# A change to a kernel

A Trainium2 kernel in raw Bass. Each change is traced through the code before it is run; then its result is given, and at the end why.

## The inputs

From the reference program:

~~~python
kernel_name = 'mk_pixart_seq_d4_seqx_r4_d05e4d'
~~~

The reference program's inputs, by name, type and shape:

~~~text
x: float32 [2, 1024, 256]
ctx_1024: float32 [2, 64, 256]
cond_1024: float32 [2, 256]
L0_xcond_Wq: float32 [256, 256]
L0_xcond_bq: float32 [256]
L0_xcond_Wkv: float32 [256, 512]
L0_xcond_bkv: float32 [512]
L0_xcond_Wp: float32 [256, 256]
L0_xcond_bp: float32 [256]
L0_xcond_Wss_q: float32 [256, 512]
L0_xcond_bss_q: float32 [512]
L0_xcond_Wss_kv: float32 [256, 512]
L0_xcond_bss_kv: float32 [512]
L1_xcond_ln_gamma: float32 [256]
L1_xcond_ln_beta: float32 [256]
L1_xcond_Wq: float32 [256, 256]
L1_xcond_Wk: float32 [256, 256]
L1_xcond_Wv: float32 [256, 256]
L1_xcond_router_W: float32 [768, 3]
L1_xcond_router_b: float32 [3]
L1_xcond_e_w1: float32 [3, 768, 512]
L1_xcond_e_b1: float32 [3, 512]
L1_xcond_e_w2: float32 [3, 512, 256]
L1_xcond_e_b2: float32 [3, 256]
L1_xcond_gate_w1: float32 [768, 256]
L1_xcond_gate_b1: float32 [256]
L1_xcond_gate_w2: float32 [256, 256]
L1_xcond_gate_b2: float32 [256]
L1_xcond_out_w: float32 [256, 256]
L1_xcond_out_b: float32 [256]
L2_xcond_W_mod: float32 [256, 1536]
L2_xcond_b_mod: float32 [1536]
L2_xcond_W_qkv: float32 [256, 768]
L2_xcond_b_qkv: float32 [768]
L2_xcond_W_proj: float32 [256, 256]
L2_xcond_b_proj: float32 [256]
L2_xcond_W_qc: float32 [256, 256]
L2_xcond_b_qc: float32 [256]
L2_xcond_W_kvc: float32 [256, 512]
L2_xcond_b_kvc: float32 [512]
L2_xcond_W_cproj: float32 [256, 256]
L2_xcond_b_cproj: float32 [256]
L2_xcond_W_mlp1: float32 [256, 1024]
L2_xcond_b_mlp1: float32 [1024]
L2_xcond_W_mlp2: float32 [1024, 256]
L2_xcond_b_mlp2: float32 [256]
L3_xcond_w_ada: float32 [256, 2304]
L3_xcond_b_ada: float32 [2304]
L3_xcond_w_qkv: float32 [256, 768]
L3_xcond_b_qkv: float32 [768]
L3_xcond_w_so: float32 [256, 256]
L3_xcond_b_so: float32 [256]
L3_xcond_w_q: float32 [256, 256]
L3_xcond_b_q: float32 [256]
L3_xcond_w_kv: float32 [256, 512]
L3_xcond_b_kv: float32 [512]
L3_xcond_w_co: float32 [256, 256]
L3_xcond_b_co: float32 [256]
L3_xcond_w_m1: float32 [256, 2048]
L3_xcond_b_m1: float32 [2048]
L3_xcond_w_m2: float32 [1024, 256]
L3_xcond_b_m2: float32 [256]
~~~

## The kernel

This version passes the check below. Parts that the changes do not touch are left out, as marked.

~~~python
from contextlib import ExitStack
import numpy as np
import concourse.bass as bass
import concourse.mybir as mybir
F32 = mybir.dt.float32
F32R = mybir.dt.float32r
ALU = mybir.AluOpType
ACT = mybir.ActivationFunctionType
X = mybir.AxisListType.X
P = 128
D = 256
KC = D // P
B = 2
L = 1024
T = L // P
NB = 2
TB = T // NB
BLK = TB * P
H = 16
HD = D // H
HC = P // HD
S = 64
# ... lines 23 to 48 left out
N_LN, N_Q, N_RES, N_CA = 8, 3, 8, 3
# ... lines 50 to 52 left out
N_RING = N_SCORE + N_SPREAD
# ... lines 54 to 56 left out
N_UNIT = T * KC
def build(nc, out, g):
    es = ExitStack()
    with es:
        base = (nc.sbuf_base + 63) // 64 * 64
        top = [base]
        def at(name, shape, dt, offset):
            return nc.alloc_sbuf_tensor_at(name, shape, dt, offset=offset)
# ... lines 65 to 73 left out
        def sem(name):
            return es.enter_context(nc.semaphore(name))
        ident = keep("ident", [P, P])
        head_mask = keep("head_mask", [P, HC])
        ones_ctx = keep("ones_ctx", [P, 32])
# ... lines 79 to 89 left out
        kT2 = keep("kT2", [P, 3, KC, B, S])
        v_ctx2 = keep("v_ctx2", [P, B, 3, HC, 32])
        kw2 = keep("kw2", [P, KC, B, S])
        N_VW = E * RH + D + E
        vw2 = keep("vw2", [S, B, N_VW])
        rc2 = keep("rc2", [P, B, E])
        mod = keep("mod", [P, N_MC])
        v_ctx = keep("v_ctx", [P, 3, HC, 32])
        kw = keep("kw", [P, KC, S])
        kT = keep("kT", [P, 3, KC, S])
        rc = keep("rc", [P, E])
        x = keep("x", [P, T, D])
        s_sel = at("s_sel", [P, 4, 4, P], F32, top[0])
        hT = keep("hT", [P, NB, KC, BLK])
# ... lines 104 to 107 left out
        mx = keep("mx", [P, 2, H])
# ... lines 109 to 117 left out
        RF = region(48 * 1024)
        assert top[0] <= nc.sbuf_usable_end, (top[0], nc.sbuf_usable_end)
        K1 = 1024
        def weights(start, items):
            made, o = [], start
            for name, shape in items:
                made.append(at(name, shape, F32, o))
                o += (int(np.prod(shape[1:])) * 4 + 31) // 32 * 32
            return made, o
        (wq0, wp0, w1, wg1, wr, w2, wg2, wout, wv2, wqk2), e0 = weights(RA, [
            ("wq0", [P, KC, D]), ("wp0", [P, KC, D]), ("w1", [P, E, KC, RH]), ("wg1", [P, KC, D]),
# ... lines 129 to 131 left out
        (wproj, wqc, wcp, wm1, wm2, wqkv3, wso, wq3, wco), e1 = weights(RC1, [
            ("wproj", [P, KC, D]), ("wqc", [P, KC, D]), ("wcp", [P, KC, D]), ("wm1", [P, KC, HID]),
            ("wm2", [P, NC_HID, D]), ("wqkv3", [P, KC, 3 * D]), ("wso", [P, KC, D]), ("wq3", [P, KC, D]),
            ("wco", [P, KC, D])])
        assert e1 <= RC2
        (w3a, w3b), e2 = weights(RC2, [("w3a", [P, KC, 2 * HID]), ("w3b", [P, NC_HID, D])])
        assert e2 <= RF
        (s_ss_q, s_ss_kv, s_mod, s_ada, s_kv0, s_q1, s_k1, s_v1, s_ev, s_an, s_gev, s_gan, s_rev, s_ran, s_kvc, s_kv3,
         s_rows, s_ctx, s_xh, s_ctxT, s_k1T, s_wqT, s_vT, s_crep, s_vb, s_silu, s_st), e3 = weights(RC1, [
# ... lines 141 to 145 left out
             ("s_ctxT", [P, 3, KC, B, 2, S]), ("s_k1T", [P, KC, B * S]), ("s_wqT", [P, KC, D]),
             ("s_vT", [P, KC, B * S]), ("s_crep", [P, KC, B, P]), ("s_vb", [P, 3, D]), ("s_silu", [P, B * KC]),
             ("s_st", [P, 16])])
        assert e3 <= top[0], (e3, top[0])
        xhat = at("xhat", [P, T, D], F32, RF)
        yT = at("yT", [P, NB, KC, BLK], F32, RF)
        taken = at("taken", [P, 2, H * S], F32, RF)
        qT = at("qT", [P, NB, KC, BLK], F32, RF + 8 * K1)
        oT = at("oT", [P, NB, KC, BLK], F32, RF + 8 * K1)
        ring = at("ring", [P, 4, BLK], F32, RF + 16 * K1)
        kblk = at("kblk", [P, KC, HC, S], F32, RF + 16 * K1)
# ... lines 157 to 163 stand in the diff
        p1T = at("p1T", [S, NB, BLK], F32, RC2 + 8 * K1)
        gT = at("gT", [P, NB, KC, BLK], F32, RC2 + 12 * K1)
        g1 = [at("g1_0", [P, KC, BLK], F32, RC2 + 20 * K1), at("g1_1", [P, KC, BLK], F32, RF + 44 * K1)]
        p1 = at("p1", [P, NB, TB, S], F32, RF + 24 * K1)
        pT = at("pT", [E, NB, BLK], F32, RF + 26 * K1)
        p_bc = at("p_bc", [P, NB, E, BLK], F32, RF + 32 * K1)
        rT = [at("rT_0", [P, KC, BLK], F32, RF + 44 * K1), at("rT_1", [P, KC, BLK], F32, RC2 + 20 * K1)]
        qx = at("qx", [P, 4, L], F32R, RA)
        kx = at("kx", [P, 4, L], F32R, RA + 16 * K1)
        dense = [at(n, [P, L], F32R, o) for n, o in (("q_hi", RC2 + 8 * K1), ("q_lo", RA + 32 * K1),
                                                     ("k_hi", RC2), ("k_lo", RC2 + 4 * K1))]
        v2 = at("v2", [P, T, H * VS + HD], F32, RC2 + 12 * K1)
        pt = at("pt", [P, 8, L], F32, RF + 16 * K1)
        accS = at("accS", [P, 2, BLK], F32, RF + 8 * K1)
        mt = at("mt", [P, T, P], F32, RF + 12 * K1)
        v3 = at("v3", [P, T, H, 32], F32, RA)
        kT3 = at("kT3", [P, NB, KC, BLK], F32, RA + 16 * K1)
        ps = es.enter_context(nc.psum_tensor("ps", [P, 8, 512], F32))
        consts_ld, rows_ld, ctx_ld = sem("consts_ld"), sem("rows_ld"), sem("ctx_ld")
        s_mod_ld, s_kv_ld, s_l1_ld, rc1_ld = sem("s_mod_ld"), sem("s_kv_ld"), sem("s_l1_ld"), sem("rc1_ld")
        ra_ld, rc2_ld, out_stored = sem("ra_ld"), sem("rc2_ld"), sem("out_stored")
        x_ld = [sem("x_ld0"), sem("x_ld1")]
        set_pe, set_act, set_dve, set_pool = sem("set_pe"), sem("set_act"), sem("set_dve"), sem("set_pool")
        dve_step, ctx_var, ctx_rstd = sem("dve_step"), sem("ctx_var"), sem("ctx_rstd")
        begun = sem("begun")
        ve_ready, rstd_ready, xhat_ready = sem("ve_ready"), sem("rstd_ready"), sem("xhat_ready")
        ln_turned, hT_ready = sem("ln_turned"), sem("hT_ready")
        q_done, qT_ready = sem("q_done"), sem("qT_ready")
# ... lines 192 to 198 stand in the diff
        lg_done, lg_sub, lg_exp, lg_ready, lg_turned, pT_made = (sem(n) for n in (
            "lg_done", "lg_sub", "lg_exp", "lg_ready", "lg_turned", "pT_made"))
        g1_done, g1_ready, g2_done, gT_ready, pbc_done, pbc_ready = (sem(n) for n in (
            "g1_done", "g1_ready", "g2_done", "gT_ready", "pbc_done", "pbc_ready"))
        mt_clear, ot_turned, passed = sem("mt_clear"), sem("ot_turned"), sem("passed")
        h1_done, h1_act, h1_ready, w2_done, rT_ready = (sem(n) for n in (
            "h1_done", "h1_act", "h1_ready", "w2_done", "rT_ready"))
        h2_done, h2_ready, w22_done = sem("h2_done"), sem("h2_ready"), sem("w22_done")
        h3_done, h3_act, h3_ready, w32_done = sem("h3_done"), sem("h3_act"), sem("h3_ready"), sem("w32_done")
        v_done, v_ready, v2_clear = sem("v_done"), sem("v_ready"), sem("v2_clear")
        ring_ready, ring_read, spread_read, hi_ready = (sem(n) for n in ("ring_ready", "ring_read", "spread_read", "hi_ready"))
        st_ready, pt_ready, pv2_done, acc_read, mt_ready = (sem(n) for n in (
            "st_ready", "pt_ready", "pv2_done", "acc_read", "mt_ready"))
        qk3_done, qk3_ready, v3_done, v3_ready, v3_clear = (sem(n) for n in (
            "qk3_done", "qk3_ready", "v3_done", "v3_ready", "v3_clear"))
        wk_ready, ws_ready, ws_read, wp_exp, wp_turned, wpT_ready, wpv_done, wo_ready = (sem(n) for n in (
# ... lines 215 to 219 left out
        def _(sp):
            sp.dma_start(ident[:, :], g["c_ident"]).then_inc(consts_ld, 16)
            sp.dma_start(head_mask[:, :], g["c_head_mask"]).then_inc(consts_ld, 16)
            sp.dma_start(ones_ctx[:, :], g["c_ones_ctx"]).then_inc(consts_ld, 16)
# ... lines 224 to 246 left out
            for tile, name, a, z in ((vb2, "L2_xcond_b_qkv", 2 * D, 3 * D), (vb3, "L3_xcond_b_qkv", 2 * D, 3 * D),
                                     (rb, "L1_xcond_router_b", 0, E)):
                sp.dma_start(tile[:, :], g[name][a:z].unsqueeze(0).broadcast_to([P, z - a])).then_inc(consts_ld, 16)
            for i, name in enumerate(("L0_xcond_bkv", "L2_xcond_b_kvc", "L3_xcond_b_kv")):
                sp.dma_start(s_vb[:, i, :], g[name][D:2 * D].unsqueeze(0).broadcast_to([P, D])).then_inc(consts_ld, 16)
# ... lines 252 to 265 left out
            def load_ra():
                for tile, name in ((wq0, "L0_xcond_Wq"), (wp0, "L0_xcond_Wp"), (wg2, "L1_xcond_gate_w2"),
# ... lines 268 to 285 left out
            with sp.Fori(0, B) as b:
                xb = g["x"][b, :, :]
                sp.wait_ge(out_stored, b * 64 + 1)
                sp.dma_start(x[:, 0:TB, :], xb[SHIFT:SHIFT + BLK, :].rearrange("(t p) d -> p t d", p=P)).then_inc(x_ld[0], 16)
                sp.dma_start(x[:, TB:T - 1, :], xb[SHIFT + BLK:L - SHIFT, :].rearrange("(t p) d -> p t d", p=P)).then_inc(x_ld[1], 16)
# ... lines 291 to 300 left out
                sp.dma_start(ob[SHIFT:SHIFT + BLK, :].rearrange("(t p) d -> p t d", p=P), x[:, 0:TB, :]).then_inc(out_stored, 16)
                sp.wait_ge(x_final, b * NB + 2)
                sp.dma_start(ob[SHIFT + BLK:L - SHIFT, :].rearrange("(t p) d -> p t d", p=P), x[:, TB:T - 1, :]).then_inc(out_stored, 16)
# ... lines 304 to 308 left out
        def _(pe):
# ... lines 310 to 321 left out
            pe.transpose(ps[:, 0, 0:N_COL], s_rows[0:N_COL, :], ident[0:N_COL, 0:N_COL]).then_inc(set_pe, 1)
# ... lines 323 to 349 left out
            for i in range(KC):
                for j in range(KC):
                    ins = pe.transpose(ps[:, 6, (j * KC + i) * P:(j * KC + i + 1) * P], s_q1[:, i, j * P:(j + 1) * P], ident[:, :])
# ... lines 353 to 379 left out
            for b in range(B):
                for c in range(KC):
                    lhsT = s_vT[:, c, b * S:(b + 1) * S]
                    st_, sp_ = c == 0, c == KC - 1
                    pe.matmul(ps[0:S, 0, D + b * 4:D + b * 4 + E], lhsT, s_rev[:, c, :], start=st_, stop=sp_)
            for b in range(B):
                for c in range(KC):
                    lhsT = s_vT[:, c, b * S:(b + 1) * S]
                    pe.matmul(ps[0:S, 1, b * D:(b + 1) * D], lhsT, s_gev[:, c, :], start=c == 0, stop=c == KC - 1)
            pe.wait_ge(set_dve, 6)
            for b in range(B):
                for e in range(E):
                    for c in range(KC):
                        lhsT = s_vT[:, c, b * S:(b + 1) * S]
                        ins = pe.matmul(ps[0:S, 2 + b * E + e, :], lhsT, s_ev[:, e, c, :], start=c == 0, stop=c == KC - 1)
# ... lines 395 to 397 left out
            with pe.Fori(0, B) as b:
# ... lines 399 to 405 left out
                def residual(i, k, turn, w=None, o_wait=None, src=oT):
                    if not turn:
                        pe.wait_ge(*o_wait)
                        linear(4 * k + 2, w, 0, src[:, k])
                        linear(4 * k + 3, w, 1, src[:, k]).then_inc(y_done, 1)
                    else:
                        pe.wait_ge(yT_ready, b * 2 * N_RES + 2 * i + k + 1)
                        for t in range(TB):
                            for c in range(KC):
                                ins = pe.transpose(ps[:, 4 * k + t // 2, t % 2 * D + c * P:t % 2 * D + (c + 1) * P],
                                                   yT[:, k, c, t * P:(t + 1) * P], ident[:, :])
                        ins.then_inc(y_turned, 1)
                def context_attention(i):
                    u0 = b * N_CA * T + T * i
                    def scores(t):
                        if t % TB == 0:
                            pe.wait_ge(qT_ready, b * 2 * N_Q + 2 * i + t // TB + 1)
                        if t == 0:
                            pe.wait_ge(kblk_ready, b * N_CA + i + 1)
                        if t >= 2:
                            pe.wait_ge(s_read, u0 + t - 1)
                        for c in range(KC):
                            ins = pe.matmul(ps[:, 2 * (t % 2) + c, :], qT[:, t // TB, c, t % TB * P:(t % TB + 1) * P],
                                            kblk[:, c, :, :].rearrange("p h s -> p (h s)"), start=True, stop=True)
# ... lines 430 to 464 stand in the diff
                    ln(0, k)
                for k in range(NB):
# ... lines 467 to 473 stand in the diff
                    ln(1, k)
                for k in range(NB):
                    pe.wait_ge(hT_ready, b * (2 * N_LN + 2) + 2 + k + 1)
                    for t in range(TB):
                        for c in range(KC):
                            ins = pe.matmul(ps[:, 4 * k + 2, t * S:(t + 1) * S], hT[:, k, c, t * P:(t + 1) * P], kw[:, c, :],
                                            start=c == 0, stop=c == KC - 1)
                    ins.then_inc(p1s_done, 1)
                for k in range(NB):
                    pe.wait_ge(p1_ready, b * NB + k + 1)
                    pe.sem_inc(passed, 1)
                    for t in range(TB):
                        ins = pe.transpose(ps[0:S, 4 * k, t * P:(t + 1) * P], p1[:, k, t, :], ident[:, :])
# ... lines 487 to 500 left out
                for k in range(NB):
                    pe.wait_ge(lg_ready, b * NB + k + 1)
                    pe.sem_inc(passed, 1)
                    for t in range(TB):
                        ins = pe.transpose(ps[0:E, 4 * k + 3, t * P:(t + 1) * P], lg[:, k, t, :], ident[:, :])
# ... lines 506 to 542 left out
                for k in range(NB):
                    residual(1, k, True)
# ... lines 545 to 556 left out
                def take(sem, n):
# ... lines 558 to 561 left out
                    read_by[place] = sem, n
# ... lines 563 to 588 left out
                def turn_maxima(p):
                    bank = take_dve()
                    pe.wait_ge(mt_ready, b * NP + p + 1)
                    for t in range(T):
                        ins = pe.transpose(ps[:, bank + t // TB, t % TB * P:(t % TB + 1) * P], mt[:, t, :], ident[:, :])
# ... lines 594 to 613 left out
                def finish(p):
                    bank = take_dve()
                    pe.wait_ge(acc_read, b * NP + p + 1)
                    for j in range(TB):
                        ins = pe.transpose(ps[:, bank, j * P:(j + 1) * P], accS[:, p % 2, j * P:(j + 1) * P], ident[:, :])
# ... lines 619 to 656 left out
                    pe.wait_ge(ring_read, b * N_SCORE + N_SCORE)
                    turn_block(k, xhat).then_inc(ot_turned, 1)
                for k in range(NB):
                    residual(2, k, False, wproj, (hT_ready, b * (2 * N_LN + 2) + 6 + k + 1), hT)
                for k in range(NB):
                    residual(2, k, True)
                for k in range(NB):
                    ln(3, k)
                for k in range(NB):
# ... lines 666 to 672 stand in the diff
                    ln(4, k)
                n0 = b * 2 * NC_HID
                for k in range(NB):
                    pe.wait_ge(hT_ready, b * (2 * N_LN + 2) + 10 + k + 1)
                    if k == 0:
                        pe.wait_ge(hT_ready, b * (2 * N_LN + 2) + 10 + 2)
                    for m in range(NC_HID + 2):
                        n = k * NC_HID + m
# ... lines 681 to 690 left out
                for k in range(NB):
                    residual(4, k, True)
# ... lines 693 to 706 left out
                u0 = b * N_UNIT
                def window_scores(u):
                    t, c = u // KC, u % KC
                    pe.wait_ge(wk_ready, u0 + u + 1)
# ... lines 711 to 713 left out
                    if u >= 2:
                        pe.wait_ge(ws_read, u0 + u - 1)
# ... lines 716 to 719 left out
                def window_turn(u):
                    pe.wait_ge(wp_exp, u0 + u + 1)
                    if u:
                        pe.wait_ge(wpT_ready, u0 + u)
                    for j in range(HC):
                        ins = pe.transpose(ps[:, 4 + j // 4, j % 4 * P:(j % 4 + 1) * P], prob[:, u % 2, j * P:(j + 1) * P], ident[:, :])
                    ins.then_inc(wp_turned, 1)
                def window_values(u):
                    t, c = u // KC, u % KC
                    pe.wait_ge(wpT_ready, u0 + u + 1)
                    if u >= 2:
                        pe.wait_ge(wo_ready, u0 + u - 1)
                    for part in range(2):
                        for odd in range(2):
                            for j in range(4):
                                h = 2 * j + odd
                                lhsT = v3[:, t, HC * c + h, :] if part == 0 else ones_win[:, odd, :]
# ... lines 737 to 747 left out
                        window_turn(u + 1)
                for k in range(NB):
                    residual(5, k, False, wso, (wo_ready, u0 + N_UNIT))
                for k in range(NB):
                    residual(5, k, True)
                for k in range(NB):
                    ln(6, k)
                for k in range(NB):
# ... lines 756 to 762 stand in the diff
                    ln(7, k)
                pe.wait_ge(rc2_ld, b * 32 + 32)
                n0 = b * 2 * NC_HID
                for k in range(NB):
                    pe.wait_ge(hT_ready, b * (2 * N_LN + 2) + 16 + k + 1)
                    if k == 0:
                        pe.wait_ge(hT_ready, b * (2 * N_LN + 2) + 16 + 2)
                    for m in range(NC_HID + 1):
# ... lines 771 to 782 left out
                for k in range(NB):
                    residual(7, k, True)
        @block.scalar
        def _(act):
# ... lines 787 to 790 left out
            for bb in range(B):
                for c in range(KC):
                    col = C_COND + bb * KC + c
                    ins = act.activation(s_crep[:, c, bb, :], colT[:, col:col + 1].broadcast_to([P, P]), ACT.Copy)
            ins.then_inc(set_act, 1)
            act.wait_ge(set_pe, 2)
            for v in (1, 2):
                for c in range(KC):
                    for dup in range(2):
                        ins = act.activation(s_ctxT[:, v, c, :, dup, :], ps[:, 1 + v, c * P:(c + 1) * P].rearrange("p (b s) -> p b s", b=B), ACT.Copy)
            ins.then_inc(set_act, 1)
            act.wait_ge(set_pe, 8)
            for bb in range(B):
                for e in range(E):
                    act.activation(vw2[:, bb, e * RH:(e + 1) * RH], ps[0:S, 2 + bb * E + e, :], ACT.Copy)
                act.activation(vw2[:, bb, MC * P:MC * P + D], ps[0:S, 1, bb * D:(bb + 1) * D], ACT.Copy)
            act.wait_ge(set_dve, 7)
            for bb in range(B):
                ins = act.activation(vw2[:, bb, MC * P + D:MC * P + D + E], ps[0:S, 0, D + bb * 4:D + bb * 4 + E], ACT.Copy)
            ins.then_inc(set_act, 1)
            with act.Fori(0, B) as b:
                act.wait_ge(begun, b + 1)
                def ln(i, k, cols):
                    act.wait_ge(ln_turned, b * 2 * N_LN + 2 * i + k + 1)
                    for c in range(KC):
                        if cols is None:
                            ins = act.activation(hT[:, k, c, :], ps[:, 4 * k + c, :], ACT.Copy)
# ... lines 818 to 821 left out
                def query(i, k, col):
                    act.wait_ge(q_done, b * 2 * N_Q + 2 * i + k + 1)
                    for c in range(KC):
                        ins = affine(qT[:, k, c, :], ps[:, 4 * k + 2 + c, :], 1.0, colT[:, col + c:col + c + 1])
                    ins.then_inc(qT_ready, 1)
                def residual(k, bank, scale, bias):
                    for c in range(KC):
                        ins = affine(yT[:, k, c, :], ps[:, bank + c, :], 1.0 if scale is None else mod[:, scale + c:scale + c + 1],
                                     bias[:, c:c + 1])
                    ins.then_inc(yT_ready, 1)
                def context_attention(i):
                    u0 = b * N_CA * T + T * i
                    def exp(t):
                        act.wait_ge(s_read, u0 + t + 1)
# ... lines 836 to 850 stand in the diff
                    query(0, k, C_BQ0)
                context_attention(0)
                for k in range(NB):
                    act.wait_ge(y_done, b * 12 + k + 1)
                    residual(k, 4 * k + 2, None, colT[:, C_BP0:C_BP0 + KC])
                for k in range(NB):
                    ln(1, k, (colT, C_GAMMA, C_BETA))
                for k in range(NB):
                    act.wait_ge(p1_sub, b * NB + k + 1)
                    act.activation(p1[:, k, :, :], p1[:, k, :, :], ACT.Exp, scale=L1_SCALE).then_inc(p1_exp, 1)
                for k in range(NB):
                    act.wait_ge(p1_turned, b * NB + k + 1)
                    act.activation(p1T[:, k, :], ps[0:S, 4 * k, :], ACT.Copy).then_inc(p1T_ready, 1)
# ... lines 864 to 871 left out
                for k in range(NB):
                    act.wait_ge(lg_turned, b * NB + k + 1)
                    act.activation(pT[:, k, :], ps[0:E, 4 * k + 3, :], ACT.Copy).then_inc(pT_made, 1)
# ... lines 875 to 879 left out
                for k in range(NB):
                    act.wait_ge(pbc_done, b * NB + k + 1)
                    for e in range(E):
                        ins = act.activation(p_bc[:, k, e, :], ps[:, 4 * k + e, :], ACT.Copy)
                    ins.then_inc(pbc_ready, 1)
                n0 = b * NB * MC
                def routed(k):
                    act.wait_ge(w2_done, n0 + k * MC + MC)
                    for c in range(KC):
                        ins = act.activation(rT[k][:, c, :], ps[:, 4 + 2 * k + c, :], ACT.Copy)
# ... lines 890 to 901 left out
                u0 = b * N_RING
                uses = [0]
                def place():
                    n = uses[0]
                    uses[0] += 1
                    act.wait_ge(ring_ready, u0 + n + 1)
# ... lines 908 to 911 left out
                def spread(p, qk):
                    if qk == 0:
                        act.activation(qx[:, p % 4, :], place(), ACT.Copy).then_inc(spread_read, 1)
# ... lines 915 to 923 left out
                def outputs(p):
                    act.wait_ge(pv2_done, b * T * NP + T * p + T)
                    if p >= 2:
                        act.wait_ge(ring_ready, u0 + turned[p - 2])
                    act.activation(accS[:, p % 2, :], ps[:, 7, :], ACT.Copy).then_inc(acc_read, 1)
# ... lines 929 to 992 left out
                u0 = b * N_UNIT
                def window_exp(u):
                    act.wait_ge(ws_read, u0 + u + 1)
                    act.activation(prob[:, u % 2, :], prob[:, u % 2, :], ACT.Exp, scale=QK_SCALE).then_inc(wp_exp, 1)
                def window_copy(u):
                    act.wait_ge(wp_turned, u0 + u + 1)
                    if u >= 2:
                        act.wait_ge(wpv_done, u0 + u - 1)
                    act.activation(wprobT[:, u % 2, :, :], ps[:, 4:6, :].rearrange("p a (j q) -> p (a j) q", q=P), ACT.Copy).then_inc(wpT_ready, 1)
# ... lines 1002 to 1032 left out
        def _(dve):
            steps = [0]
            def link(ins):
                steps[0] += 1
                ins.then_inc(dve_step, 1)
                dve.wait_ge(dve_step, steps[0])
# ... lines 1039 to 1054 left out
            link(dve.tensor_tensor(mod2[:, :, 0:N_MOD], ps[:, 4, 0:N_MOD * B].rearrange("p (n b) -> p b n", b=B),
                                   colT[:, 0:N_MOD].unsqueeze(1).broadcast_to([P, B, N_MOD]), ALU.add))
            for m in SCALES:
                ins = dve.tensor_scalar(mod2[:, :, m:m + KC], mod2[:, :, m:m + KC], 1.0, None, ALU.add)
            for i, m in enumerate(GATED):
                o = M_BG + KC * i
                ins = dve.tensor_tensor(mod2[:, :, o:o + KC], mod2[:, :, m:m + KC],
                                        colT[:, o:o + KC].unsqueeze(1).broadcast_to([P, B, KC]), ALU.mult)
            link(ins)
            dve.wait_ge(set_pe, 2)
            for c in range(KC):
                for b in range(B):
                    for dup in range(2):
                        ins = dve.tensor_scalar(s_ctxT[:, 0, c, b, dup, :], ps[:, 1, c * P + b * S:c * P + (b + 1) * S],
                                                mod2[:, b, M_SC_KV + c:M_SC_KV + c + 1], mod2[:, b, M_SH_KV + c:M_SH_KV + c + 1], ALU.mult, ALU.add)
            ins.then_inc(set_dve, 1)
            dve.wait_ge(set_pe, 4)
            dve.tensor_tensor(mod2[:, :, M_HB:N_MC], ps[:, 5, 0:(N_MC - M_HB) * B].rearrange("p (n b) -> p b n", b=B),
                              colT[:, M_HB:N_MC].unsqueeze(1).broadcast_to([P, B, N_MC - M_HB]), ALU.add)
# ... lines 1074 to 1086 left out
            for i, bank in enumerate((3, 6, 7)):
                for b in range(B):
                    for odd in range(2):
                        r = slice(S * odd, S * odd + S)
                        ins = dve.tensor_tensor(v_ctx2[r, b, i, :, HD * odd:HD * odd + HD],
                                                ps[r, bank, b * D:(b + 1) * D].rearrange("p (j c) -> p j c", c=2 * HD)[:, :, HD * odd:HD * odd + HD],
                                                s_vb[r, i, :].rearrange("p (j c) -> p j c", c=2 * HD)[:, :, HD * odd:HD * odd + HD], ALU.add)
# ... lines 1094 to 1099 left out
            with dve.Fori(0, B) as b:
# ... lines 1101 to 1103 left out
                dve.tensor_copy(v_ctx[:, :, :, :], v_ctx2[:, b, :, :, :])
                dve.tensor_copy(kT[:, :, :, :], kT2[:, :, :, b, :])
# ... lines 1106 to 1109 left out
                def statistics(i, k):
                    for t in range(TB):
                        ins = dve.bn_stats(st[:, k, t, :], x[:, TB * k + t, :])
                    link(ins)
                    for t in range(TB):
                        ins = dve.bn_aggr(mv[:, k, t, :], st[:, k, t, :])
                    link(ins)
                    dve.tensor_scalar(ve[:, k, :], mv[:, k, :, 1], EPS5 if i < 2 else EPS6, None, ALU.add).then_inc(ve_ready, 1)
                def normalise(i, k):
                    dve.wait_ge(rstd_ready, b * 2 * N_LN + 2 * i + k + 1)
                    for t in range(TB):
                        ins = dve.tensor_scalar(xhat[:, TB * k + t, :], x[:, TB * k + t, :], mv[:, k, t, 0:1], rstd[:, k, t:t + 1], ALU.subtract, ALU.mult)
                    ins.then_inc(xhat_ready, 1)
                def residual(i, k):
                    dve.wait_ge(y_turned, b * 2 * N_RES + 2 * i + k + 1)
                    return dve.tensor_tensor(x[:, TB * k:TB * (k + 1), :].rearrange("p t d -> p (t d)"),
                                             x[:, TB * k:TB * (k + 1), :].rearrange("p t d -> p (t d)"),
                                             ps[:, 4 * k:4 * k + 2, :].rearrange("p a n -> p (a n)"), ALU.add)
                def residual_norm(i):
                    link(residual(i, 0))
                    statistics(i + 1, 0)
                    link(residual(i, 1))
                    normalise(i + 1, 0)
                    statistics(i + 1, 1)
# ... lines 1134 to 1142 stand in the diff
                        return ps[:, 2 * (t % 2):2 * (t % 2) + 2, :].rearrange("p a (h s) -> p (a h) s", s=S)
                    def take_top(t):
                        tk = taken[:, t % 2, :].rearrange("p (h s) -> p h s", s=S)
                        sc = heads(t)
                        for h in range(H):
                            ins = dve.max(m8[:, t % 2, h, 0:8], sc[:, h, :])
                        link(ins)
                        for h in range(H):
                            ins = dve.match_replace(tk[:, h, :], m8[:, t % 2, h, 0:8], sc[:, h, :], LOWEST)
                        link(ins)
                        for h in range(H):
                            ins = dve.max(m8[:, t % 2, h, 8:16], tk[:, h, :])
                        link(ins)
                        for h in range(H):
                            ins = dve.match_replace(tk[:, h, :], m8[:, t % 2, h, 8:16], tk[:, h, :], LOWEST)
                        link(ins)
                    def centre(t):
                        dve.wait_ge(s_ready, u0 + t + 1)
                        if i == 2:
                            dve.sem_inc(passed, 1)
                            take_top(t)
                            top = m8[:, t % 2, :, 0]
                        else:
                            link(dve.tensor_reduce(mx[:, t % 2, :], heads(t), X, ALU.max))
                            top = mx[:, t % 2, :]
                        if t >= 2:
                            dve.wait_ge(p_turned, u0 + t - 1)
                        dve.tensor_tensor(prob[:, t % 2, :].rearrange("p (h s) -> p h s", s=S), heads(t),
                                          top.unsqueeze(2).broadcast_to([P, H, S]), ALU.subtract).then_inc(s_read, 1)
# ... lines 1172 to 1196 stand in the diff
                normalise(0, 0)
                statistics(0, 1)
                normalise(0, 1)
                build_keys(0)
                context_attention(0)
                residual_norm(0)
                for k in range(NB):
                    dve.wait_ge(p1s_done, b * NB + k + 1)
                    sc = ps[:, 4 * k + 2, 0:TB * S].rearrange("p (t s) -> p t s", s=S)
                    link(dve.tensor_reduce(r1m[:, k, :], sc, X, ALU.max))
                    dve.tensor_tensor(p1[:, k, :, :], sc, r1m[:, k, :].unsqueeze(2).broadcast_to([P, TB, S]), ALU.subtract).then_inc(p1_sub, 1)
                for k in range(NB):
                    dve.wait_ge(p1_exp, b * NB + k + 1)
                    link(dve.tensor_reduce(r1m[:, k, :], p1[:, k, :, :], X, ALU.add))
                    link(dve.reciprocal(r1m[:, k, :], r1m[:, k, :]))
                    dve.tensor_tensor(p1[:, k, :, :], p1[:, k, :, :], r1m[:, k, :].unsqueeze(2).broadcast_to([P, TB, S]), ALU.mult).then_inc(p1_ready, 1)
                for k in range(NB):
                    dve.wait_ge(lg_done, b * NB + k + 1)
                    link(dve.tensor_tensor(lg[:, k, :, :], ps[:, 4 * k + 3, 0:TB * 4].rearrange("p (t e) -> p t e", e=4)[:, :, 0:E],
                                           rc[:, :].unsqueeze(1).broadcast_to([P, TB, E]), ALU.add))
                    link(dve.tensor_reduce(rm[:, k, :], lg[:, k, :, :], X, ALU.max))
                    dve.tensor_tensor(lg[:, k, :, :], lg[:, k, :, :], rm[:, k, :].unsqueeze(2).broadcast_to([P, TB, E]), ALU.subtract).then_inc(lg_sub, 1)
                for k in range(NB):
                    dve.wait_ge(lg_exp, b * NB + k + 1)
                    link(dve.tensor_reduce(rm[:, k, :], lg[:, k, :, :], X, ALU.add))
                    link(dve.reciprocal(rm[:, k, :], rm[:, k, :]))
                    dve.tensor_tensor(lg[:, k, :, :], lg[:, k, :, :], rm[:, k, :].unsqueeze(2).broadcast_to([P, TB, E]), ALU.mult).then_inc(lg_ready, 1)
                dve.wait_ge(pbc_ready, b * NB + NB)
                n0 = b * NB * MC
                for n in range(NB * MC):
                    dve.wait_ge(h1_act, n0 + n + 1)
                    dve.tensor_tensor(ring[:, n % 4, :], ring[:, n % 4, :], p_bc[:, n // MC, n % MC // 4, :], ALU.mult).then_inc(h1_ready, 1)
                for k in range(NB):
                    dve.wait_ge(y_done, b * 12 + 2 + k + 1)
                    for m in range(KC):
                        ins = dve.scalar_tensor_tensor(yT[:, k, m, :], ps[:, (2, 4)[k] + m, :], colT[:, C_OUTB + m:C_OUTB + m + 1], gT[:, k, m, :], ALU.add, ALU.mult)
                    ins.then_inc(yT_ready, 1)
                residual_norm(1)
                for k in range(NB):
                    dve.wait_ge(v_done, b * NB + k + 1)
                    for j in range(2):
                        t = TB * k + 2 * j
                        ins = dve.tensor_tensor(v2[:, t:t + 2, 0:H * VS].rearrange("p t (h d) -> p t h d", d=VS)[:, :, :, 0:HD], ps[:, 4 * k + 2 + j, :].rearrange("p (t h d) -> p t h d", t=2, d=HD),
                                                vb2[:, :].rearrange("p (h d) -> p h d", d=HD).unsqueeze(1).broadcast_to([P, 2, H, HD]), ALU.add)
                    ins.then_inc(v_ready, 1)
                u0 = b * N_RING
                uses = [0]
                def place():
                    n = uses[0]
                    uses[0] += 1
                    dve.wait_ge(ring_ready, u0 + n + 1)
# ... lines 1248 to 1256 left out
                def maxima(p):
                    dve.wait_ge(ring_read, b * N_SCORE + reads())
                    link(dve.tensor_copy(mh[:, :, :], mm[:, :, :]))
# ... lines 1260 to 1265 left out
                def finish(p):
                    acc = place()[:, 0:BLK].rearrange("p (j e h c) -> p j e h c", j=TB, e=2, h=2)
                    link(dve.reciprocal(fr[:, p % 2, :, :].rearrange("p j (e h) -> p j e h", h=2), acc[:, :, :, :, HD]))
                    for half in range(2):
                        ins = dve.tensor_tensor(xhat[:, half * TB:(half + 1) * TB, 2 * HD * p:2 * HD * (p + 1)].rearrange("p t (e d) -> p t e d", d=HD),
                                                acc[:, :, :, half, 0:HD],
                                                fr[:, p % 2, :, :].rearrange("p j (e h) -> p j e h", h=2)[:, :, :, half].unsqueeze(3).broadcast_to([P, TB, 2, HD]), ALU.mult)
# ... lines 1273 to 1304 left out
                for k in range(NB):
                    dve.wait_ge(v3_done, b * NB + k + 1)
                    for j in range(2):
                        t = TB * k + 2 * j
                        for odd in range(2):
                            o = HD * odd
                            ins = dve.tensor_tensor(
                                v3[:, t:t + 2, :, :].rearrange("p t (j o) d -> p t j o d", o=2)[:, :, :, odd, o:o + HD],
                                ps[:, 4 * k + j, :].rearrange("p (t j d) -> p t j d", t=2, d=2 * HD)[:, :, :, o:o + HD],
                                vb3[:, :].rearrange("p (j d) -> p j d", d=2 * HD)[:, :, o:o + HD].unsqueeze(1).broadcast_to([P, 2, H // 2, HD]), ALU.add)
                    ins.then_inc(v3_ready, 1)
                w0 = b * N_UNIT
                def window_centre(u):
                    dve.wait_ge(ws_ready, w0 + u + 1)
                    sc = ps[:, 2 * (u % 2):2 * (u % 2) + 2, :].rearrange("p a (h s) -> p (a h) s", s=P)
                    link(dve.tensor_reduce(mx[:, u % 2, 0:HC], sc, X, ALU.max))
                    if u >= 2:
                        dve.wait_ge(wp_turned, w0 + u - 1)
                    dve.tensor_tensor(prob[:, u % 2, :].rearrange("p (h s) -> p h s", s=P), sc,
                                      mx[:, u % 2, 0:HC].unsqueeze(2).broadcast_to([P, HC, P]), ALU.subtract).then_inc(ws_read, 1)
                def window_divide(u):
                    t, c = u // KC, u % KC
                    dve.wait_ge(wpv_done, w0 + u + 1)
                    r = rs[:, u % 2 * P:(u % 2 + 1) * P]
                    link(dve.reciprocal(r, ps[:, 6 + u % 2, P:2 * P]))
                    dve.tensor_tensor(oT[:, t // TB, c, t % TB * P:(t % TB + 1) * P], ps[:, 6 + u % 2, 0:P], r, ALU.mult).then_inc(wo_ready, 1)
# ... lines 1331 to 1341 left out
                for n in range(NB * NC_HID):
                    m = n % NC_HID
                    dve.wait_ge(h3_act, n0 + n + 1)
                    dve.scalar_tensor_tensor(ring[:, n % 4, :], ps[:, 2 * (n % 2) + 1, :], colT[:, C_BM13 + NC_HID + m:C_BM13 + NC_HID + m + 1],
                                             ring[:, n % 4, :], ALU.add, ALU.mult).then_inc(h3_ready, 1)
                for k in range(NB):
                    residual(7, k).then_inc(x_final, 1)
                dve.wait_ge(x_final, b * NB + NB)
        @block.gpsimd
        def _(pool):
# ... lines 1352 to 1355 left out
            with pool.Fori(0, B) as b:
# ... lines 1357 to 1368 left out
                pool.memset(v2[:, :, H * VS:], 0.0)
                pool.memset(v2[:, :, 0:H * VS].rearrange("p t (h d) -> p t h d", d=VS)[:, :, :, HD:VS], 1.0).then_inc(v2_clear, 1)
# ... lines 1371 to 1373 left out
                pool.memset(pairs[:, :, 0, HD:2 * HD], 0.0)
                pool.memset(pairs[:, :, 1, 0:HD], 0.0).then_inc(v3_clear, 1)
# ... lines 1376 to 1378 left out
                u0 = b * N_UNIT
                for u in range(N_UNIT):
                    t, c = u // KC, u % KC
                    if u % N_UNIT in (0, N_UNIT // 2):
                        pool.wait_ge(qk3_ready, b * NB + t // TB + 1)
                    if u >= 2:
                        pool.wait_ge(ws_ready, u0 + u - 1)
                    pool.tensor_tensor(wkblk[:, u % 2, :, :], kT3[:, t // TB, c, t % TB * P:(t % TB + 1) * P].unsqueeze(1).broadcast_to([P, HC, P]),
                                       head_mask[:, :].unsqueeze(2).broadcast_to([P, HC, P]), ALU.mult).then_inc(wk_ready, 1)
                ln(6)
                ln(7)
# ... lines 1390 to 1396 stand in the diff
    sel = np.zeros((P, 4, 4, P), np.float32)
    d = np.arange(HD)
    for pp in range(4):
        for e in range(2):
            r = 32 * pp + HD * e + d
            for part, places in enumerate(((0, 2), (1,), (0, 1), (2,))):
                for place in places:
                    sel[r, pp, part, 64 * e + HD * place + d] = 1
    k_aug = np.zeros((P, 1), np.float32)
    k_aug[[48, 49, 64 + 48, 64 + 49]] = -1
    sel3 = np.zeros((E, E, P), np.float32)
    sel3[np.arange(E), np.arange(E)] = 1
    return {"c_ident": np.eye(P, dtype=np.float32), "c_head_mask": head_mask, "c_ones_ctx": ones_ctx,
            "c_ones_win": ones_win, "c_sel": sel, "c_k_aug": k_aug, "c_sel3": sel3}
def kernel(**inputs):
    import concourse.bacc as bacc
    from concourse.bass_utils import run_bass_kernel_spmd
    arrays = {n: np.ascontiguousarray(np.asarray(a)) for n, a in inputs.items()}
# ... lines 1415 to 1422 left out
    return np.asarray(result.results[0]["out_0_dram"])
~~~

## The check

Each version is built for the chip and then run in the instruction-level simulator with its race detector on. The run must end, and the outputs must be finite and agree with the reference within bounds. A version can fail by a data race, a semaphore race, a deadlock, NaN or inf, wrong values, a read of memory that it has not written, or a refusal by the build. The simulator fills memory that was never written with NaN and refuses most reads of bytes that still belong to an earlier tile.

## Change 1, to the kernel above

~~~diff
--- before.py
+++ after.py
@@ -157,7 +157,9 @@
         rs = at("rs", [P, BLK], F32, RF + 20 * K1)
         m8 = at("m8", [P, 2, H, TOPK], F32, RF + 22 * K1)
         prob = at("prob", [P, 2, 1024], F32, RF + 24 * K1)
-        probT = at("probT", [P, HC, BLK], F32, RF + 32 * K1)
+        probT = at("probT", [P, 2, HC, P], F32, RF + 32 * K1)
+        vx = at("vx", [P, HC, 64], F32, RF + 40 * K1)
+        o_tok = at("o_tok", [P, 2, D], F32, RF + 42 * K1)
         wprobT = at("wprobT", [P, 2, HC, P], F32, RF + 32 * K1)
         wkblk = at("wkblk", [P, 2, HC, P], F32, RF + 40 * K1)
         vw = at("vw", [S, N_VW], F32, RC2)
@@ -192,7 +194,7 @@
         kblk_ready, s_ready, s_read, p_exp, p_turned, pT_ready = (sem(n) for n in (
             "kblk_ready", "s_ready", "s_read", "p_exp", "p_turned", "pT_ready"))
         top_exp = sem("top_exp")
-        pv_done, oT_ready = sem("pv_done"), sem("oT_ready")
+        pv_done, o_ready, o_turned, oT_ready = sem("pv_done"), sem("o_ready"), sem("o_turned"), sem("oT_ready")
         y_done, yT_ready, y_turned, x_final = sem("y_done"), sem("yT_ready"), sem("y_turned"), sem("x_final")
         p1s_done, p1_sub, p1_exp, p1_ready, p1_turned, p1T_ready = (sem(n) for n in (
             "p1s_done", "p1_sub", "p1_exp", "p1_ready", "p1_turned", "p1T_ready"))
@@ -430,35 +432,38 @@
                         ins.then_inc(s_ready, 1)
                     def turn(t):
                         pe.wait_ge(p_exp, u0 + t + 1)
-                        if t == 0:
-                            pe.wait_ge(qT_ready, b * 2 * N_Q + 2 * i + 2)
-                        elif t % TB:
+                        if t:
                             pe.wait_ge(pT_ready, u0 + t)
-                        else:
-                            pe.wait_ge(oT_ready, b * 2 * N_CA + 2 * i + t // TB)
                         for j in range(HC):
                             ins = pe.transpose(ps[:, 4 + j // 4, j % 4 * P:(j % 4 + 1) * P], prob[:, t % 2, j * P:(j + 1) * P], ident[:, :])
                         ins.then_inc(p_turned, 1)
-                    def values(k):
-                        pe.wait_ge(pT_ready, u0 + TB * k + TB)
-                        if k:
-                            pe.wait_ge(oT_ready, b * 2 * N_CA + 2 * i + k)
+                    def values(t):
+                        pe.wait_ge(pT_ready, u0 + t + 1)
+                        if t == 0:
+                            pe.wait_ge(qT_ready, b * 2 * N_Q + 2 * i + 2)
+                        else:
+                            pe.wait_ge(o_ready, u0 + t)
+                        for j in range(HC):
+                            ins = pe.matmul(ps[:, 6, 64 * j:64 * (j + 1)], probT[:, t % 2, j, :], vx[:, j, :], start=True, stop=True)
+                        ins.then_inc(pv_done, 1)
+                    def turn_outputs(t):
+                        pe.wait_ge(o_ready, u0 + t + 1)
+                        if t:
+                            pe.wait_ge(oT_ready, u0 + t)
                         for c in range(KC):
-                            o_bank, sum_bank = ((6, 7), (4, 5))[c]
-                            for j in range(4):
-                                pe.matmul(ps[32 * j:32 * j + 32, o_bank, :], v_ctx[:, i, 4 * c + j, :], probT[:, 4 * c + j, :], start=True, stop=True)
-                            for j in range(4):
-                                ins = pe.matmul(ps[32 * j:32 * j + 32, sum_bank, :], ones_ctx[:, :], probT[:, 4 * c + j, :], start=True, stop=True)
-                            ins.then_inc(pv_done, 1)
+                            ins = pe.transpose(ps[:, 7, t % 2 * D + c * P:t % 2 * D + (c + 1) * P], o_tok[:, t % 2, c * P:(c + 1) * P], ident[:, :])
+                        ins.then_inc(o_turned, 1)
                     scores(0)
                     scores(1)
-                    for t in range(T):
+                    for t in range(T + 2):
                         if t + 2 < T:
                             scores(t + 2)
-                        turn(t)
-                        if t == TB - 1:
-                            values(0)
-                    values(1)
+                        if t < T:
+                            turn(t)
+                        if 1 <= t <= T:
+                            values(t - 1)
+                        if t >= 2:
+                            turn_outputs(t - 2)
                 pe.wait_ge(ra_ld, b * N_RA + N_RA)
                 pe.wait_ge(begun, b + 1)
                 for k in range(NB):
@@ -467,7 +472,7 @@
                     query(0, k, 0, wq0)
                 context_attention(0)
                 for k in range(NB):
-                    residual(0, k, False, wp0, (oT_ready, b * 2 * N_CA + k + 1))
+                    residual(0, k, False, wp0, (oT_ready, b * N_CA * T + TB * k + TB))
                 for k in range(NB):
                     residual(0, k, True)
                 for k in range(NB):
@@ -666,7 +671,7 @@
                     query(1, k, 8, wqc)
                 context_attention(1)
                 for k in range(NB):
-                    residual(3, k, False, wcp, (oT_ready, b * 2 * N_CA + 2 + k + 1))
+                    residual(3, k, False, wcp, (oT_ready, b * N_CA * T + T + TB * k + TB))
                 for k in range(NB):
                     residual(3, k, True)
                 for k in range(NB):
@@ -756,7 +761,7 @@
                     query(2, k, 14, wq3)
                 context_attention(2)
                 for k in range(NB):
-                    residual(6, k, False, wco, (oT_ready, b * 2 * N_CA + 4 + k + 1))
+                    residual(6, k, False, wco, (oT_ready, b * N_CA * T + 2 * T + TB * k + TB))
                 for k in range(NB):
                     residual(6, k, True)
                 for k in range(NB):
@@ -836,15 +841,21 @@
                         act.activation(prob[:, t % 2, :], prob[:, t % 2, :], ACT.Exp, scale=QK_SCALE).then_inc(top_exp if i == 2 else p_exp, 1)
                     def copy(t):
                         act.wait_ge(p_turned, u0 + t + 1)
-                        if t == TB:
-                            act.wait_ge(pv_done, b * 4 * N_CA + 4 * i + 2)
-                        act.activation(probT[:, :, t % TB * P:(t % TB + 1) * P], ps[:, 4:6, :].rearrange("p a (j q) -> p (a j) q", q=P),
-                                       ACT.Copy).then_inc(pT_ready, 1)
+                        if t >= 2:
+                            act.wait_ge(pv_done, u0 + t - 1)
+                        act.activation(probT[:, t % 2, :, :], ps[:, 4:6, :].rearrange("p a (j q) -> p (a j) q", q=P), ACT.Copy).then_inc(pT_ready, 1)
+                    def outputs(t):
+                        act.wait_ge(o_turned, u0 + t + 1)
+                        act.activation(oT[:, t // TB, :, t % TB * P:(t % TB + 1) * P], ps[:, 7, t % 2 * D:(t % 2 + 1) * D].rearrange("p (c q) -> p c q", c=KC),
+                                       ACT.Copy).then_inc(oT_ready, 1)
                     exp(0)
-                    for t in range(T):
+                    for t in range(T + 2):
                         if t + 1 < T:
                             exp(t + 1)
-                        copy(t)
+                        if t < T:
+                            copy(t)
+                        if t >= 2:
+                            outputs(t - 2)
                 for k in range(NB):
                     ln(0, k, (mod, M_SC_Q, M_SH_Q))
                 for k in range(NB):
@@ -1134,9 +1145,10 @@
                     normalise(i + 1, 1)
                 def build_keys(i):
                     for c in range(KC):
-                        ins = dve.tensor_tensor(kblk[:, c, :, :], kT[:, i, c, :].unsqueeze(1).broadcast_to([P, HC, S]),
+                        dve.tensor_tensor(kblk[:, c, :, :], kT[:, i, c, :].unsqueeze(1).broadcast_to([P, HC, S]),
                                                 head_mask[:, :].unsqueeze(2).broadcast_to([P, HC, S]), ALU.mult)
-                    ins.then_inc(kblk_ready, 1)
+                    dve.tensor_copy(vx[:, :, 0:2 * HD], v_ctx[:, i, :, :])
+                    dve.tensor_copy(vx[:, :, 2 * HD:], ones_ctx[:, :].unsqueeze(1).broadcast_to([P, HC, 64 - 2 * HD])).then_inc(kblk_ready, 1)
                 def context_attention(i):
                     u0 = b * N_CA * T + T * i
                     def heads(t):
@@ -1172,25 +1184,26 @@
                     def mask(t):
                         dve.wait_ge(top_exp, b * T + t + 1)
                         dve.scalar_tensor_tensor(prob[:, t % 2, :], taken[:, t % 2, :], LOWEST, prob[:, t % 2, :], ALU.is_equal, ALU.mult).then_inc(p_exp, 1)
-                    def divide(k):
-                        for c in range(KC):
-                            o_bank, sum_bank = ((6, 7), (4, 5))[c]
-                            dve.wait_ge(pv_done, b * 4 * N_CA + 4 * i + 2 * k + c + 1)
-                            link(dve.reciprocal(rs[:, :], ps[:, sum_bank, :]))
-                            ins = dve.tensor_tensor(oT[:, k, c, :], ps[:, o_bank, :], rs[:, :], ALU.mult)
-                            if c == 0:
-                                link(ins)
-                        ins.then_inc(oT_ready, 1)
+                    def divide(t):
+                        dve.wait_ge(pv_done, u0 + t + 1)
+                        o = ps[:, 6, :].rearrange("p (j c) -> p j c", j=HC)
+                        r = rs[:, t % 2 * H:(t % 2 + 1) * H].rearrange("p (j a) -> p j a", a=2)
+                        link(dve.reciprocal(r, o[:, :, 2 * HD:2 * HD + 2]))
+                        if t >= 2:
+                            dve.wait_ge(o_turned, u0 + t - 1)
+                        dve.tensor_tensor(o_tok[:, t % 2, :].rearrange("p (j a d) -> p j a d", j=HC, a=2), o[:, :, 0:2 * HD].rearrange("p j (a d) -> p j a d", a=2),
+                                          r.unsqueeze(3).broadcast_to([P, HC, 2, HD]), ALU.mult).then_inc(o_ready, 1)
                     centre(0)
-                    for t in range(1, T):
-                        if t == TB + 2:
-                            divide(0)
-                        centre(t)
-                        if i == 2:
-                            mask(t - 1)
+                    centre(1)
                     if i == 2:
-                        mask(T - 1)
-                    divide(1)
+                        mask(0)
+                    for t in range(T + 1):
+                        if t + 2 < T:
+                            centre(t + 2)
+                        if i == 2 and t + 1 < T:
+                            mask(t + 1)
+                        if t >= 1:
+                            divide(t - 1)
                 dve.wait_ge(x_ld[0], b * 16 + 16)
                 statistics(0, 0)
                 dve.wait_ge(x_ld[1], b * 48 + 48)
@@ -1390,7 +1403,7 @@
 def constants():
     row = np.arange(P)
     head_mask = (row[:, None] // HD == np.arange(HC)).astype(np.float32)
-    ones_ctx = (row[:, None] // S == np.arange(2 * HD) // HD).astype(np.float32)
+    ones_ctx = (row[:, None] // S == np.arange(64 - 2 * HD)).astype(np.float32)
     ones_win = np.zeros((P, 2, 2 * HD), np.float32)
     ones_win[:, 0, :HD] = 1
     ones_win[:, 1, HD:] = 1
~~~

### Trace

1. Hunks in order.
 - Buffers: `probT` becomes `[P, 2, HC, P]` at RF+32K; `vx` `[P, 8, 64]` at RF+40K and `o_tok` `[P, 2, 256]` at RF+42K are new.
 - Semaphores: `o_ready` and `o_turned` are new.
 - PE: `turn` loses its qT/oT waits; `values(t)` now runs per tile into bank 6; `turn_outputs(t)` writes bank 7; the loop runs T+2 trips.
 - PE `residual` waits 0, 3 and 6: new `oT_ready` counts.
 - ACT: `copy` waits on `pv_done`; `outputs` writes `oT` from bank 7.
 - DVE: `build_keys` also fills `vx`; `divide(t)` reads bank 6 and writes `o_tok`; the centre/mask/divide order is new.
 - Constants: `ones_ctx` is a one-hot over 32 columns.

2. Bytes. HD=16, HC=8, KC=2, T=8, TB=4. `probT` is 2·8·128·4 = 8 KiB (32K–40K), `vx` 8·64·4 = 2 KiB (40K–42K), `o_tok` 2·256·4 = 2 KiB (42K–44K). All lie inside the 48K region. `prob` ends at 32K, and `rs` uses 32 floats of its 2 KiB. Nothing live in the same attention overlaps. The phases that share these bytes include `p_bc`, `pt`, `wprobT` and `wkblk`; step 9 takes `p_bc`, `pt` and `wkblk`.

3. Arithmetic. `probT[:, t%2, j, :]` has 128 rows (two heads × 64 keys) and 128 tokens. The matmul `lhsT.T @ rhs` with `vx[:, j, :]` gives 128 tokens × 64 columns. Columns 0–31 come from `v_ctx[:, i, j, :]`, filled block-diagonally by setup (rows 0–63 in columns 0–15, rows 64–127 in 16–31). Columns 32 and 33 are the sums, since `row // S == arange(32)` puts rows 0–63 in column 0 and rows 64–127 in column 1. Is the slice `64 * j` inside one bank? 8·64 = 512 floats, exactly bank 6. Each matmul is a complete group with start and stop, so the bank-wide clearing of written bits described by the Trainium skill's PSUM page harms nothing: no later matmul accumulates there.

4. Divide. `r` is `[P, 8, 2]`, from `o[:, :, 32:34]`, linked before use. The product is `[P, 8, 2, 16]` with one PSUM input, legal for VectorE; three free dims, as in `finish`. `o_tok` comes out in head order h = 2j+a, feature 16h+d. Transposing chunk c puts feature 128c+row on partitions, which is the old layout `32*j` within `4*c+j`. `outputs` stores `[P, 2, 128]` into `oT`, same shape as the source half of bank 7. The zero columns 34–63 are never inverted.

5. PSUM hand-offs.
 - Bank 6: `values(0)` waits `qT_ready` for k=1, so ACT has left banks 6 and 7. `values(3)` waits `o_ready >= u0+3`, raised by `divide(2)`'s last read. `divide(3)` waits `pv_done >= u0+4`.
 - Bank 7: `turn_outputs(1)` waits `oT_ready >= u0+1`, so `outputs(0)` is finished even though the halves differ. The whole bank is handed over each time.
 - Banks 4 and 5: does `turn(0)` need the removed `qT_ready` wait? Query uses banks 2,3 and 6,7. Banks 4,5 were last used by `ln` k=1, which ACT read before `hT_ready`; the query's inputs come from that `hT`, and `scores` follow it. `turn(t)` then waits `pT_ready >= u0+t`. No collision appears.

6. Slots. `copy(2)` waits `pv_done >= u0+1`, the last read of `probT` slot 0 by `values(0)`; `copy(7)` waits u0+6, that is `values(5)`. `divide(2)` waits `o_turned >= u0+1` before rewriting `o_tok` slot 0; `divide(7)` waits u0+6. `rs` halves are touched by DVE only, and `link` orders the read. `oT` shares its bytes with `qT`: `outputs(t)` overwrites block t only, and `scores(t)` had finished by `s_ready`, `s_read`, and so on to `o_turned`. Block 3 does not touch block 4, which `scores(4)` reads.

7. Deadlock, trip 0. PE issues `scores(0)`, `scores(1)`, then `scores(2)` needs `s_read` 1. DVE runs `centre(0)`, `centre(1)`, which need only scores. For i == 2 `mask(0)` needs `exp(0)`, first on ACT. PE `turn(0)` proceeds, then DVE `centre(2)` passes `p_turned` 1. Trip t=4: `values(3)` needs `copy(3)` (ACT trip 3, after `exp(4)`, which needs `centre(4)` of DVE trip 2) and `divide(2)` of DVE trip 3, which needs `values(2)` of PE trip 3. `turn_outputs(2)` needs `divide(2)` and `outputs(1)`, of ACT trip 3. DVE `divide(3)` needs `values(3)` and `turn_outputs(1)`, PE trips 4 and 3. Last trips: t=8 does `values(7)` and `turn_outputs(6)`; DVE t=8 does `divide(7)`; t=9 does `turn_outputs(7)` and `outputs(7)`. Every need points to an earlier position; no cycle.

8. Masking order. New sequence: centre 0, 1, mask 0, centre 2, mask 1. `taken[t%2]` is rewritten by `centre(2)` after `mask(0)` on the same DVE queue, the old sequence too. Counters: one `pv_done`, `o_ready`, `o_turned` and `oT_ready` per tile, 24 per b, matching `b * N_CA * T + T * i`. Residual counts are 4 and 8, then +8, +16: right. Each of `pv_done`, `o_ready`, `o_turned` and `oT_ready` has one incrementing engine. `residual` k=1 writes banks 6,7 after `oT_ready` 8; k=0 writes 2,3 after `centre(7)`.

9. Does `vx` have its sources, and are its bytes free? `v_ctx` is copied by DVE at the top of b; the links inside `statistics` stand between that and `build_keys(0)`, as for `kT`. `ones_ctx` arrives on `consts_ld` beside `head_mask` and `s_vb`, which DVE already reads; the DVE wait itself is left out. The `kblk_ready` increment moved to the last DVE copy, and `scores(0)` waits it before any `values`. For i=1 and 2 the bytes last held `pt` and `wkblk`; the call sites of `build_keys(1)` and `(2)` are left out, but a place after the preceding phase's `finish` or `window_divide` is ordered behind PE's last reads. Pool's `wkblk` writes wait `qk3_ready`, which follows attention 1 on PE. `p_bc` is written after `pbc_done`, later than all reads of attention 0.

10. First batch: setup arrays run from RC1 up to `e3 <= top[0]` and may cover RF+40K, and DVE now writes there in `build_keys(0)` where ACT wrote later before. The order against PE's last setup reads rests on lines that are left out. `kblk` and `xhat` are DVE writes in the same region at that time. No printed line shows a fault.

11. Weighing: layout, counts, banks and progress all agree. The riskiest new access is DVE's early write of `vx`; its consumer side closes with `pe.wait_ge(kblk_ready, b * N_CA + i + 1)`, while its reuse side rests partly on unprinted lines. The forecast is a pass, with a data race at that write as the remaining chance.

Verdict before the run: it passes the check (chance of passing: 80 in 100).

### Result

The version passed the check.

## Why change 1 passed

A near version failed with a data race:

~~~text
PsumBankConflict: PSUM bank conflict (core 0): PE WRITE(ps) and the earlier Activation READ(ps) both use PSUM bank 7, partitions 0-31, and nothing orders them: the earlier instruction is Activation instruction #39 and engine PE is only synchronized with Activation instructions through #38.
Prior Instruction I-5266 : ACT Activation wait:S[o_turned]>=R[Activation_tmp_5242] out=[dt.float32@oT_139_set:[[2048, 128], [512, 2], [1, 128]]] in=[dt.float32@ps_set+3584:[[4096, 128], [1, 256]], 0, 1, 0] func=ActivationFunctionType.Copy  update:S[oT_ready]++1
[cut]
~~~

From that version to this one:

~~~diff
--- before.py
+++ after.py
@@ -449,6 +449,6 @@
                     def turn_outputs(t):
                         pe.wait_ge(o_ready, u0 + t + 1)
-                        if t >= 2:
-                            pe.wait_ge(oT_ready, u0 + t - 1)
+                        if t:
+                            pe.wait_ge(oT_ready, u0 + t)
                         for c in range(KC):
                             ins = pe.transpose(ps[:, 7, t % 2 * D + c * P:t % 2 * D + (c + 1) * P], o_tok[:, t % 2, c * P:(c + 1) * P], ident[:, :])
~~~

The tightest place is PSUM bank 7. `turn_outputs(t)` writes half `t % 2` of it, while ACT's `outputs` copies the other half out to `oT`. The two halves are different bytes, so a two-slot wait looks sufficient, as it is for `probT` and `o_tok` in SBUF. But both halves are one bank. The Trainium skill's PSUM page states the deciding rule: two engines on one bank and 32-partition quadrant collide even at disjoint columns, so the guard must go by bank.

The line that keeps it is `pe.wait_ge(oT_ready, u0 + t)` under `if t:`. Before `turn_outputs(1)` writes, `outputs(0)` must have finished; before `turn_outputs(7)`, `outputs(6)`.

The near version waited `u0 + t - 1`, and only from t = 2, so the previous tile's copy could still be reading. Its message names exactly this: a PE write and an ACT read of bank 7, where PE is synchronized through Activation instruction #38 and the read is #39. I-5266 waits on `o_turned` and increments `oT_ready`, which is `outputs`. Its source offset 3584 is bank 7's start, 7·512, so it reads the even half, and the PE write is likely the next tile's transpose into the odd half.

Bank 6 is kept the same way by `pe.wait_ge(o_ready, u0 + t)`.

On a chip. No chip run of this version is shown, and a pass in the simulator leaves that open.

The trace in hindsight. The forecast was right. Step 5 decided it: "even though the halves differ. The whole bank is handed over each time" is the very point the near version missed.

Step 4 is right in "The zero columns 34–63 are never inverted": `vx` columns 34–63 are indeed zero and `reciprocal` reads only 32 and 33, so the statement stands. Step 8's counts also hold: 3·8 = 24 per b, residual thresholds 4 and 8, then offsets 8 and 16.

Steps 9 and 10 rested on left-out lines: the call sites of `build_keys(1)` and `build_keys(2)`, DVE's `consts_ld` wait, and the order against PE's last setup reads. The pass settles these doubts for the simulator's race detector only.

To carry over. When a change splits a PSUM bank into two halves passed between engines, check that each write waits for the other engine's latest read of that bank, not just of the same half.
